# A change to a kernel

A Trainium2 kernel in raw Bass. Each change is traced through the code before it is run; then its result is given, and at the end why.

## The inputs

The reference program's inputs, by name, type and shape:

~~~text
x: float32 [16, 112, 256]
ctx_1024: float32 [16, 375, 256]
g_xattn: float32 [2]
g_ffn: float32 [2]
L0_xattn_ln_gamma: float32 [256]
L0_xattn_ln_beta: float32 [256]
L0_xattn_w_q: float32 [256, 1024]
L0_xattn_w_kv: float32 [256, 2048]
L0_xattn_w_out: float32 [1024, 256]
L0_xattn_b_out: float32 [256]
L0_xattn_gate: float32 [1]
L0_ffn_w_freq_real: float32 [256, 256]
L0_ffn_w_freq_imag: float32 [256, 256]
L0_ffn_bias: float32 [256]
L1_xattn_Wq: float32 [256, 256]
L1_xattn_bq: float32 [256]
L1_xattn_Wk: float32 [256, 256]
L1_xattn_bk: float32 [256]
L1_xattn_Wv: float32 [256, 256]
L1_xattn_bv: float32 [256]
L1_ffn_scale: float32 [256]
L1_ffn_gate_w: float32 [16, 256]
L1_ffn_gate_b: float32 [16]
L1_ffn_mlp1_w: float32 [16, 512, 256]
L1_ffn_mlp1_b: float32 [16, 512]
L1_ffn_mlp2_w: float32 [16, 256, 256]
L1_ffn_mlp2_b: float32 [16, 256]
~~~

## The kernel

This version passes the check below. Parts that the changes do not touch are left out, as marked.

~~~python
from contextlib import ExitStack
import numpy as np
import concourse.bass as bass
from concourse import mybir
F32 = mybir.dt.float32
F32R = mybir.dt.float32r
I32 = mybir.dt.int32
ALU = mybir.AluOpType
ACT = mybir.ActivationFunctionType
AX = mybir.AxisListType
B, TQ, D = 16, 112, 256
SK = 375
KT = D // 128
NH, DH = 16, 64
NP = NH // 2
INNER = NH * DH
KEYT, NKEY = 125, 3
SKE = SK + 1
NE, TOPK = 16, 4
# ... lines 20 to 32 left out
AB_WIDTH = 40
# ... lines 34 to 37 left out
XB, YB = 6, 10
# ... lines 39 to 51 left out
class Event:
    def __init__(self, handle, per, unit=1):
        self.handle, self.per, self.unit = handle, per, unit
    def wait_ge(self, eng, step, k, shift=0):
        n = step.off + shift
        fixed = (self.per * n + k) * self.unit
        if step.reg is None:
            if fixed > 0:
                eng.wait_ge(self.handle, fixed)
        else:
            eng.wait_ge(self.handle, step.reg * (self.per * self.unit) + fixed)
    def done(self, ins):
        ins.then_inc(self.handle, self.unit)
class Step:
    def __init__(self, reg, off, par, heads=True, tail=True, load=True):
        self.reg, self.off, self.par = reg, off, par
        self.heads, self.tail, self.load = heads, tail, load
# ... lines 69 to 74 left out
class Chain:
    def __init__(self, eng, semaphore):
        self.eng, self.semaphore, self.n = eng, semaphore, 0
    def __call__(self, ins):
        ins.then_inc(self.semaphore, 1)
        self.n += 1
    def wait_ge(self):
        self.eng.wait_ge(self.semaphore, self.n)
class Count:
    def __init__(self, handle):
        self.handle = handle
    def wait_ge(self, eng, n):
        if n > 0:
            eng.wait_ge(self.handle, n)
    def done(self, ins):
        ins.then_inc(self.handle, 1)
PERIOD = 2 * NP
BATCH = [Step(None, b, b % 2) for b in range(B)]
def due(slot, at):
    b, rest = divmod(slot - at, PERIOD)
    return BATCH[b] if rest == 0 and 0 <= b < B else None
# ... lines 96 to 100 left out
def build(nc, x, ctx, g_xattn, g_ffn, ln_gamma, ln_beta, w_q, w_kv, w_out, b_out, gate, w_re, w_im,
# ... lines 102 to 104 left out
    with top:
        def sb(name, shape, dt=F32, scope=top):
            return scope.enter_context(nc.sbuf_tensor(name, shape, dt))
        def sem(name):
            return top.enter_context(nc.semaphore(name))
        def event(name, per, unit=1):
            return Event(sem(name), per, unit)
        ident = sb("ident", [128, 128])
        earlier = sb("earlier", [128, NE, NE])
        ones = sb("ones", [128, 128], F32R)
        seen = sb("seen", [TQ, NE], F32R)
# ... lines 116 to 138 left out
        base = nc.dram_tensor("base", (B * TQ, D), F32).ap()
# ... lines 140 to 142 left out
        def load_expert(eng, n):
            (room, slot), e = ROOMS[n], TURN[n]
            at = room[:, slot * 1024:(slot + 1) * 1024]
# ... lines 146 to 157 left out
        def turn_half(eng, n, half, bank):
            room, slot = ROOMS[n]
            at = room[:, slot * 1024 + half * 512:slot * 1024 + (half + 1) * 512]
# ... lines 161 to 176 left out
        def weights_turned(eng, n):
            for half in range(2):
                c_wlo.wait_ge(eng, 2 * S_USE[n] + half - 1)
                c_wt.done(turn_half(eng, n, half, WB[half]))
        def weights_high(eng, n):
            for half in range(2):
                c_wt.wait_ge(eng, 2 * S_USE[n] + half + 1)
                c_whi.done(eng.activation(split_place(n, half, 0), WB[half][:, :], ACT.Copy))
        def weights_low(eng, n):
            for half in range(2):
                c_whi.wait_ge(eng, 2 * S_USE[n] + half + 1)
                c_wlo.done(eng.tensor_tensor(split_place(n, half, 1), WB[half][:, :],
                                             split_place(n, half, 0).bitcast(F32), ALU.subtract))
        program(nc, sb, event, sem, banks, ident, k_low, qx_lo, zeros, earlier, ones, seen, sel, tile_f, wkv, stage_w, tile_bufs,
# ... lines 191 to 194 left out
def program(nc, sb, event, sem, banks, ident, k_low, qx_lo, zeros, earlier, ones, seen, sel, tile_f, wkv, stage_w, tile_bufs,
            b1_r, w_e, zb, c_wt, c_wlo, turn_half, split_place, weights_turned, weights_high, weights_low, load_expert, base, entries,
# ... lines 197 to 200 left out
    with scope:
        def t(name, shape, dt=F32):
            return sb(name, shape, dt, scope)
        wkv_hi, wkv_lo = wkv
        wq = t("wq", [128, KT, INNER])
# ... lines 206 to 209 left out
        ctxT_hi[0] = t("ctxT_hi0", [128, KT, SKE], F32R)
        ctxT_lo[0] = t("ctxT_lo0", [128, KT, SKE], F32R)
        for n in (1, 2):
# ... lines 213 to 223 stand in the diff
        oT = t("oT", [128, NP, TQ])
        ctxT_hi[1] = t("ctxT_hi1", [128, KT, SKE], F32R)
        ctxT_lo[1] = t("ctxT_lo1", [128, KT, SKE], F32R)
        ctx_in[0] = t("ctx_in0", [128, NKEY, D])
# ... lines 228 to 235 left out
        negmax = t("negmax", [TQ, NH])
        rowsum = t("rowsum", [TQ, NH])
        rinv = t("rinv", [TQ, NH])
        ln_h = t("ln_h", [TQ, 12])
        xb0 = t("xb0", [128, D])
        qk_hi = t("qk_hi", [128, KT, TQ], F32R)
# ... lines 242 to 254 stand in the diff
        GAMMA, BETA, BQ, BK, RMS = range(5)
        row_rms = t("row_rms", [128, D])
        gbrow = t("gbrow", [128, NE])
        gt = t("gt", [128, 7])
        consts = t("consts", [128, 3])
        before = t("before", [TQ, TQ], F32R)
# ... lines 261 to 267 stand in the diff
        cmp_a = t("cmp_a", [TQ, NE, NE])
        cmp_b = t("cmp_b", [TQ, NE, NE])
# ... lines 270 to 278 left out
        at = t("at", [TQ, TOPK], I32)
        row = t("row", [TQ, D])
# ... lines 281 to 287 stand in the diff
        first, sums, plan = t("first", [TQ, NE]), t("sums", [TQ, 4]), t("plan", [TQ, 2])
        need = cmp_b
        onehot = t("onehot", [TQ, 2, NE])
        first_i, first_p_i = t("first_i", [TQ, 1], I32), t("first_p_i", [TQ, 1], I32)
# ... lines 292 to 297 stand in the diff
        KV = [ps_kv[:, n, :] for n in range(2)]
        OT = ps_ot[:, 0, :]
        TL = ps_ot[:, 1, :]
# ... lines 301 to 304 left out
        T, H, Y = S, PT, OT
# ... lines 306 to 311 left out
        s_b2 = sem("s_b2")
# ... lines 313 to 318 left out
        s_wkv_lo = [sem(f"s_wkv_lo{n}") for n in range(4)]
        s_su_pe = sem("s_su_pe")
# ... lines 321 to 327 stand in the diff
        f_z = [sem(f"f_z{n}") for n in range(YB)]
        f_zb = [sem(f"f_zb{n}") for n in range(B)]
# ... lines 330 to 336 left out
        e_x = event("e_x", 1, 16)
        e_ctx = event("e_ctx", 1, 16)
        kv_pe, kv_act, kv_dve = sem("kv_pe"), sem("kv_act"), sem("kv_dve")
        e_mv_h = event("e_mv_h", 1)
        e_rs_h = event("e_rs_h", 1)
        e_xn = event("e_xn", 1)
        f_q, f_k = sem("f_q"), [sem(f"f_k{n}") for n in range(2)]
        e_s = event("e_s", NP)
        e_max = event("e_max", NP)
        e_exp = event("e_exp", NH)
        e_rinv = event("e_rinv", NP)
        e_prob = event("e_prob", NP)
        e_pt_pe = event("e_pt_pe", NP)
# ... lines 350 to 355 stand in the diff
        e_tl_act = event("e_tl_act", 7)
        e_tl_dve = event("e_tl_dve", 6)
        e_mv_t = event("e_mv_t", 3)
        e_rs_t = event("e_rs_t", 3)
        e_n = event("e_n", 3)
        e_n3 = event("e_n3", 1)
        e_xb = event("e_xb", 3)
        e_bias1 = event("e_bias1", 1)
        e_gmax = event("e_gmax", 1)
        e_gexp = event("e_gexp", 1)
        e_route = event("e_route", 1)
        e_pool = event("e_pool", 1)
        e_mask = event("e_mask", 1)
        e_seen = event("e_seen", 1)
        e_sent = event("e_sent", 1)
        e_at = event("e_at", 1)
        scale_h = float(DH) ** -0.5
        scale_1 = float(D) ** -0.5
        PASSES = ((0, 0), (0, 1), (1, 0))
        HI_HI, HI_LO, LO_HI = (slice(at, at + NE) for at in (0, 32, 64))
# ... lines 376 to 383 stand in the diff
        KV_AT = (("v", 1, 0), ("x", 0, -5), ("k", 2, 1), ("q", 0, -3), ("r", 0, 36), ("k", 7, 10),
                 ("v", 3, 6), ("q", 1, 3), ("v", 4, 9), ("c", 0, -5), ("c", 1, -4), ("k", 5, 7),
                 ("k", 0, -3), ("v", 2, 2), ("e", 0, 39), ("k", 4, 5), ("v", 5, 10), ("k", 6, 9),
                 ("k", 3, 3), ("k", 1, -1), ("v", 0, -1))
        KV_ONCE = [("w", 2 * n + half, B - 1, at) for n, at in ON_KV.items() for half in range(2)]
# ... lines 389 to 394 left out
        AT_T0A = 19
        FIRST, LAST = AT_LN, PERIOD * (B - 1) + 56
# ... lines 397 to 403 stand in the diff
            own += [(BATCH[b], kind, n) for kind, n, b, at in KV_ONCE if PERIOD * b + at == slot]
            return [use for use in own if use[0]]
        AT_PLAN = {PLANNED[0]: tuple(range(41, 51)), PLANNED[1]: (40, 41, 41, 42, 42, 43, 43, 44, 44, 45)}
        AT_LIST_P, AT_LIST = 46, {PLANNED[0]: 52, PLANNED[1]: 47}
        KV_ORDER = [(kind, n, step.off) for slot in range(FIRST, LAST) for step, kind, n in kv_groups(slot)]
        KV_USE = {use: i for i, use in enumerate(KV_ORDER)}
        KV_HI, KV_LO, ONLY_DVE = [0], [0], "enpol"
        for kind, n, b in KV_ORDER:
            KV_HI.append(KV_HI[-1] + int(kind not in ONLY_DVE))
            KV_LO.append(KV_LO[-1] + int(kind != "x"))
        Q_MOVES, K_MOVES = 2 * 16, 2 * 16
        def queries(b, half):
            return Q_MOVES * (2 * b + half)
        def keys(b, p):
            return K_MOVES * ((NP * b + p) // 2)
        def use_of(step, kind, n):
            return KV_USE[kind, n, step.off]
# ... lines 421 to 427 left out
        ST_WK, ST_RE, ST_IM, ST_COS, ST_SIN, ST_NSIN, ST_A, ST_B = range(0, 8 * KT, KT)
# ... lines 429 to 440 left out
        def wait_turned(eng, n):
            if n in ON_S:
                c_wt.wait_ge(eng, 2 * S_USE[n] + 2)
            else:
                eng.wait_ge(kv_pe, use_of(BATCH[B - 1], "w", 2 * n + 1) + 1)
# ... lines 446 to 463 left out
        def _(eng):
# ... lines 465 to 475 left out
            def store_base(b):
                eng.wait_ge(kv_dve, KV_LO[use_of(BATCH[b], "e", 0) + 1])
                eng.dma_start(base[b * TQ:(b + 1) * TQ, :], base_row[:, :]).then_inc(f_base, 16)
# ... lines 479 to 495 left out
            def move(step, kind, n):
# ... lines 497 to 504 left out
                if kind == "k":
                    eng.wait_ge(kv_dve, KV_LO[use_of(step, kind, n) + 1])
# ... lines 507 to 510 left out
            STAGED = {4: (ST_WK, Wk1, ld_stage), 5: (ST_A, Wq1, ld_stage), 8: (ST_RE, w_re, ld_dft),
                      9: (ST_COS, dft[0], ld_dft), 10: (ST_IM, w_im, ld_dft), 11: (ST_SIN, dft[1], ld_dft),
                      12: (ST_NSIN, dft[2], ld_dft)}
            for g in range(FIRST, LAST_BODY + 13):
# ... lines 515 to 517 left out
                if g == -7:
                    e_xn.wait_ge(eng, BATCH[0], 1)
# ... lines 520 to 523 left out
                if g in STAGED:
                    at, w, sem_ = STAGED[g]
                    load(stage[:, at:at + KT, :], wide(w), sem_)
                if 13 <= g < 17:
                    rows_ = slice((g - 13) * 256, (g - 12) * 256)
# ... lines 529 to 546 left out
                if nx and nx.off >= 2:
                    e_xn.wait_ge(eng, BATCH[nx.off - 1], 1)
                    e_xb0.wait_ge(eng, BATCH[nx.off - 2], 1)
                    load_x(nx.off)
                nx = due(g, -16)
                if nx and nx.off >= 2:
                    eng.wait_ge(kv_pe, use_of(BATCH[nx.off - 1], "c", 0) + 1)
                    if nx.off >= 3:
                        e_tl.wait_ge(eng, BATCH[nx.off - 3], 8)
# ... lines 556 to 568 left out
            eng.wait_ge(kv_pe, max(use_of(BATCH[B - 1], "k", NP - 1), use_of(BATCH[B - 1], "v", 5)) + 1)
# ... lines 570 to 573 left out
            for k in range(TILES):
# ... lines 575 to 578 left out
                if k in (0, N_A):
                    eng.wait_ge(kv_dve, OWNED[plan_of(k)])
# ... lines 581 to 586 left out
                if k in PAD_AT:
                    eng.wait_ge(s_pad, 1)
                    eng.wait_ge(s_blank, 1)
# ... lines 590 to 594 left out
            eng.wait_ge(f_base, 16 * B)
            eng.dma_start(base_sb[0:TQ, :, :], base.rearrange("(b t) d -> t b d", t=TQ)).then_inc(f_base_in, 16)
# ... lines 597 to 611 left out
            for n in range(YB):
                eng.wait_ge(f_z[n], 16 * len(range(n, TILES, YB)))
            eng.wait_ge(f_out, 16 * B)
        @block.gpsimd
        def _(eng):
# ... lines 617 to 628 left out
            eng.affine_select(out=ident[:, :], in_=ident[:, :], compare_op=ALU.not_equal, fill=1.0,
                              base=0, pattern=[[-1, 128]], channel_multiplier=1).then_inc(s_ident, 1)
            def constants():
# ... lines 632 to 639 left out
                for c in range(TOPK):
                    eng.memset(choice[:, c:c + 1], float(c))
                eng.iota(region_i[:, :], pattern=[[REGION, NE]], base=0, channel_multiplier=0)
                eng.iota(small_i[:, 0:NE], pattern=[[TILE, NE]], base=TILE, channel_multiplier=0)
                eng.iota(small_i[:, NE:2 * NE], pattern=[[REGION // TILE, NE]], base=0, channel_multiplier=0)
                eng.iota(small_i[:, 2 * NE:2 * NE + 1], pattern=[[0, 1]], base=0, channel_multiplier=1
                         ).then_inc(s_zero, 1)
                eng.wait_ge(s_zero, 2)
                eng.tensor_copy(region[:, :], region_i[:, :])
# ... lines 649 to 657 stand in the diff
                                  base=0, pattern=[[1, NE], [-1, NE]], channel_multiplier=0).then_inc(s_zero, 1)
            def tail(g):
                tb = due(g, 21)
                if tb:
                    e_xb.done(eng.tensor_tensor(xb1[:, :], x1[:, :], rows[0:TQ, 1, :], ALU.add))
                tb = due(g, 22)
                if tb:
                    e_mv_t.wait_ge(eng, tb, 2)
                    e_rs_t.done(eng.tensor_tensor(ln_t[:, 9:10], ln_t[:, 8:9], consts[0:TQ, 0:1], ALU.pow))
                tb = due(g, 32)
# ... lines 668 to 674 stand in the diff
                    e_xb.done(eng.tensor_tensor(xm[:, :], xm[:, :], x3[:, :], ALU.add))
            def tail_end(g):
                tb = due(g, 19)
# ... lines 678 to 684 left out
                if tb:
                    e_mv_t.wait_ge(eng, tb, 3)
                    e_rs_t.done(eng.tensor_tensor(ln_t[:, 10:12], ln_t[:, 8:10],
                                                  consts[0:TQ, 0:1].broadcast_to([TQ, 2]), ALU.pow))
                tb = due(g, 34)
                if tb:
# ... lines 691 to 693 left out
                    e_n.wait_ge(eng, tb, 3)
                    for c in range(TOPK):
                        eng.tensor_scalar(entry[:, c, PLACE:PLACE + 1], tile_f[0:TQ, :], float(TOPK),
                                          float(tb.off * TQ * TOPK + c), ALU.mult, ALU.add)
                    e_sent.done(eng.tensor_tensor(row[:, :], tn[:, :], row_rms[0:TQ, :], ALU.mult))
                tb = due(g, 38)
                if tb:
                    eng.wait_ge(kv_dve, KV_LO[use_of(tb, "r", 0) + 1])
                    e_seen.done(eng.tensor_tensor(seen[:, :], seen[:, :].bitcast(F32), mask[:, :].bitcast(F32), ALU.add))
                for c in range(TOPK):
                    tb = due(g, AT_SEND[c])
                    if tb:
# ... lines 706 to 709 left out
                        eng.indirect_dma_start(
                            entries.rearrange("n (t k) -> (n t) k", k=2),
                            bass.IndirectOffsetOnAxis(at[:, c:c + 1], 0), entry[:, c, :], None
                            ).then_inc(f_sent, 16)
# ... lines 714 to 719 stand in the diff
                if g == AT_ZEROS:
                    eng.memset(zeros, 0.0).then_inc(s_fill, 1)
                if g == AT_FILL:
                    eng.wait_ge(s_su, len(SETUP))
                    eng.memset(filler[:, :, :], 0.0)
                    eng.iota(filler_i[:, :], pattern=[[1, 2 * TILE]], base=PLACES, channel_multiplier=2 * TILE
# ... lines 726 to 728 left out
            def tile(k):
                j = k - 6
                if 0 <= j < TILES:
                    n = ORDER[j]
                    eng.wait_ge(kv_dve, listed_by(j))
                    c_yb.wait_ge(eng, j + 1)
                    eng.indirect_dma_start(places[:, :], bass.IndirectOffsetOnAxis(place_i[:, n:n + 1], 0),
                                           ysb[:, j % YB, :], None).then_inc(f_z[j % YB], 16)
            def lists(g):
                if g == PERIOD * PLANNED[1] + AT_LIST_P:
                    eng.wait_ge(s_plan, 2)
                    eng.wait_ge(kv_pe, use_of(BATCH[PLANNED[0]], "l", 0) + 1)
                    eng.wait_ge(f_sent, 16 * TOPK * B)
# ... lines 742 to 757 left out
            for g in range(FIRST, LAST):
# ... lines 759 to 761 left out
                nx = due(g, AT_LN)
                if nx:
                    e_mv_h.wait_ge(eng, nx, 1)
                    e_rs_h.done(eng.tensor_tensor(ln_h[:, 9:10], ln_h[:, 8:9], consts[0:TQ, 0:1], ALU.pow))
# ... lines 766 to 771 stand in the diff
                        e_rinv.wait_ge(eng, st, p + 1)
                        e_prob.done(eng.tensor_tensor(
                            prob[0:TQ, p % 2, :, :], prob[0:TQ, p % 2, :, :],
                            rinv[:, 2 * p:2 * p + 2].unsqueeze(2).broadcast_to([TQ, 2, SK]), ALU.mult))
# ... lines 776 to 807 left out
        def _(eng):
# ... lines 809 to 814 left out
            def split(n):
                eng.wait_ge(ld_wkv[n], 16)
                eng.activation(w_kv_part(wkv_hi, n), w_kv_part(w_kv_in, n), ACT.Copy).then_inc(s_wkv, 1)
            def projection(step, kind, n):
# ... lines 819 to 823 left out
                if kind == "x":
                    for k in range(KT):
                        ins = eng.activation(xnT[:, k, :], bank[:, k * TQ:(k + 1) * TQ], ACT.Identity,
                                             bias=cols[:, BETA, k:k + 1], scale=cols[:, GAMMA, k:k + 1])
                if kind == "r":
                    eng.activation(rT[HI_HI, :], bank[0:NE, 0:TQ], ACT.Copy)
                    ins = eng.activation(rT[HI_LO, :], bank[0:NE, 0:TQ], ACT.Copy)
                if kind == "w":
                    if n == 2 * 1:
                        e_xb0.wait_ge(eng, BATCH[B - 1], 1)
                    ins = eng.activation(split_place(n // 2, n % 2, 0), bank[:, :], ACT.Copy)
                if kind == "c":
                    ins = eng.activation(ctxT_hi[step.par][:, n, 0:SK], bank[:, 0:SK], ACT.Copy)
                if kind == "q":
                    for head in range(2):
                        own = slice(64 * head, 64 * head + 64)
                        ins = eng.activation(
                            qx_hi[own, head, n * NP // 2:(n + 1) * NP // 2, :].rearrange("p a t -> p (a t)"),
                            bank[own, 0:NP // 2 * TQ], ACT.Copy, scale=scale_h)
                if kind == "k":
# ... lines 844 to 851 stand in the diff
                e_pt_pe.wait_ge(eng, st, p - 1)
                for half in range(2):
                    h = 2 * p + half
                    e_exp.done(eng.activation(prob[0:TQ, p % 2, half, :], S[0:TQ, half, 0:SK], ACT.Exp,
                                              bias=negmax[:, h:h + 1], accum_out=rowsum[:, h:h + 1]))
            def normed(tb, n):
                e_tl.wait_ge(eng, tb, n + 1)
                e_tl_act.done(eng.activation(nT[:, :, :].rearrange("p k t -> p (k t)"),
                                             TL[:, 0:KT * TQ], ACT.Copy, scale=-0.5))
            def tail(g):
                tb = due(g, 22)
# ... lines 863 to 902 left out
            def tile(k):
# ... lines 904 to 912 left out
                if 0 <= j < TILES:
                    n = ORDER[j]
                    eng.wait_ge(kv_dve, listed_by(j))
                    c_y.wait_ge(eng, j + 1)
                    if j >= YB:
                        eng.wait_ge(f_z[j % YB], 16 * (j // YB))
                    c_yb.done(eng.activation(ysb[:, j % YB, :], Y[:, 0:D], ACT.Copy,
                                             scale=weight[:, n:n + 1]))
            for g in range(FIRST, LAST):
# ... lines 922 to 929 left out
                if g == 20:
                    eng.wait_ge(ld_b1, 32)
# ... lines 932 to 946 stand in the diff
                    for step, kind, n in kv_groups(g):
                        projection(step, kind, n)
                    for p in range(NP):
                        st = due(g, AT_S[p])
                        if st:
                            exponents(st, p)
                    for p in range(NP):
                        st = due(g, AT_PT[p])
                        if st:
                            e_pt_pe.wait_ge(eng, st, p + 1)
                            e_o.wait_ge(eng, st, p)
                            e_pt_hi.done(eng.activation(
                                pT_hi[:, :, :, :].rearrange("p h k t -> p h (k t)"),
                                PT[0:KEYT, :, 0:NKEY * TQ], ACT.Copy))
                    tail_end(g)
                else:
                    for p in range(NP):
# ... lines 964 to 974 stand in the diff
                        if st:
                            exponents(st, p)
                    for p in range(NP):
                        st = due(g, AT_PT[p])
                        if st:
                            e_pt_pe.wait_ge(eng, st, p + 1)
                            e_o.wait_ge(eng, st, p)
                            e_pt_hi.done(eng.activation(
                                pT_hi[:, :, :, :].rearrange("p h k t -> p h (k t)"),
                                PT[0:KEYT, :, 0:NKEY * TQ], ACT.Copy))
                    for k in SLOT_TILES.get(g - LAST_BODY, ())[:1]:
# ... lines 986 to 989 left out
                if g - LAST_BODY in S_AT:
# ... lines 991 to 999 left out
        def _(eng):
            ch, ct = Chain(eng, s_ch), Chain(eng, s_ct)
            eng.memset(qx_lo[64:128, :, :, :].bitcast(F32), 0.0).then_inc(s_low, 1)
            def setup(n):
                eng.wait_ge(s_su_pe, n + 1)
                at = {0: ST_WK, 1: ST_A, 4: ST_A, 5: ST_B}.get(n)
                if n in (0, 1):
                    ins = eng.tensor_copy(stage[:, at:at + KT, :].rearrange("p k n -> p (k n)"), TL[:, :])
                if n == 2:
                    eng.tensor_copy(nT[:, :, :], cols[:, BQ, :].unsqueeze(2).broadcast_to([128, KT, TQ]))
                    ins = eng.tensor_scalar(wqk[:, :, :].rearrange("p k n -> p (k n)"), TL[:, :],
                                            scale_1, None, ALU.mult)
                if n == 3:
                    eng.tensor_scalar(qbk[:, :], TL[:, 0:KT], scale_1, None, ALU.mult)
                    eng.tensor_copy(kbq[:, :], TL[:, KT:2 * KT])
                    for m in range(HT):
                        half = slice(m * 128, (m + 1) * 128)
# ... lines 1017 to 1021 left out
                    ins = eng.tensor_copy(gwT[:, :, :].rearrange("p k n -> p (k n)"),
                                          TL[:, AT_GW:AT_GW + KT * NE])
                if n in (4, 5):
                    ins = eng.tensor_scalar(stage[:, at:at + KT, :].rearrange("p k n -> p (k n)"),
                                            TL[:, :], 1.0 / D, None, ALU.mult)
                if n == 6:
                    ins = eng.tensor_copy(fmix[:, :, :].rearrange("p k n -> p (k n)"), TL[:, :])
                ins.then_inc(s_su, 1)
            def projection(step, kind, n):
# ... lines 1031 to 1037 left out
                if kind == "r":
                    eng.tensor_tensor(rT[LO_HI, :], bank[0:NE, 0:TQ], rT[HI_HI, :].bitcast(F32), ALU.subtract)
                    ins = eng.tensor_tensor(pos[:, :], bank[0:TQ, 256:256 + NE], region[:, :], ALU.add)
                if kind == "n":
                    ins = eng.tensor_copy(n_e[:, :], bank[0:TQ, 0:NE])
                if kind == "o":
                    which = PLANNED.index(step.off)
                    own = slice((TILE_A, TILE_B)[which], (TILE_B, TILE_P)[which])
# ... lines 1046 to 1048 left out
                    ins = eng.tensor_copy(owner_i[:, 2 * which * AB_WIDTH:2 * (which + 1) * AB_WIDTH],
                                          bank[0:1, 0:2 * AB_WIDTH])
                if kind == "l":
                    which = PLANNED.index(step.off)
                    own = slice((TILE_A, TILE_B)[which], (TILE_B, TILE_P)[which])
                    wide = (N_A, N_B)[which]
                    eng.tensor_copy(place_i[:, own], bank[:, 0:wide])
                    ins = eng.tensor_copy(weight[:, own], bank[:, wide:2 * wide])
                if kind == "p":
                    eng.tensor_copy(place_i[:, TILE_P:TILES], bank[:, PLACE * N_P:(PLACE + 1) * N_P])
# ... lines 1059 to 1066 stand in the diff
                                            split_place(n // 2, n % 2, 0).bitcast(F32), ALU.subtract)
                if kind == "c":
                    ins = eng.tensor_tensor(ctxT_lo[step.par][:, n, 0:SK], bank[:, 0:SK],
                                            ctxT_hi[step.par][:, n, 0:SK].bitcast(F32), ALU.subtract)
                if kind == "q":
                    for head in range(2):
                        own = slice(64 * head, 64 * head + 64)
                        pairs = slice(n * NP // 2, (n + 1) * NP // 2)
                        ins = eng.scalar_tensor_tensor(
# ... lines 1076 to 1078 left out
                            ALU.subtract)
                if kind == "k":
                    if keys(step.off, n):
                        eng.wait_ge(f_k[n % 2], keys(step.off, n))
# ... lines 1083 to 1091 stand in the diff
                chain.wait_ge()
                chain(eng.bn_aggr(at[:, 6:8], at[:, 0:6]))
                chain.wait_ge()
# ... lines 1095 to 1099 left out
            def ahead(g):
                nx = due(g, AT_LN)
# ... lines 1102 to 1106 left out
                nx = due(g, AT_XN)
# ... lines 1108 to 1149 left out
            def tail(g):
# ... lines 1151 to 1176 left out
                if tb:
# ... lines 1178 to 1180 left out
                    eng.wait_ge(kv_dve, KV_LO[use_of(tb, "r", 0) + 1])
# ... lines 1182 to 1256 left out
            def make_plan(tb, n):
                early = tb.off == PLANNED[0]
                if n == 0:
                    wide_sum(full[:, :], over(n_e[:, :]), along(steps[:, :]), ALU.is_ge)
                    if not early:
                        ct(eng.tensor_tensor(todo[:, :], n_e[:, :], region[:, :], ALU.add))
                        ct.wait_ge()
                        eng.tensor_copy(pad_i[:, :], todo[:, :]).then_inc(s_pad, 1)
# ... lines 1265 to 1267 left out
                if n == 1 and not early:
                    eng.wait_ge(s_pad, 1)
# ... lines 1270 to 1277 left out
                    eng.tensor_copy(first_p_i[:, :], sums[:, 0:1]).then_inc(s_plan, 1)
# ... lines 1279 to 1301 left out
                if n == 7:
                    ct(eng.tensor_scalar(plan[:, 0:1], sums[:, 1:2], NE - 1.0, None, ALU.min))
                    ct(eng.tensor_scalar(sums[:, 2:3], sums[:, 1:2], NE - 0.5, NONE - float(SURE[1] - N_A),
                                         ALU.is_ge, ALU.mult))
                    ct.wait_ge()
                    ct(eng.scalar_tensor_tensor(sums[:, 3:4], sums[:, 0:1], tile_f[0:TQ, :], sums[:, 2:3], ALU.add,
                                                ALU.add))
                    ct.wait_ge()
                if n == 8:
                    ct(eng.tensor_scalar(plan[:, 1:2], sums[:, 3:4], float(NONE), float(TILE), ALU.min, ALU.mult))
                    ct.wait_ge()
                    eng.tensor_copy(first_i[:, :], sums[:, 3:4]).then_inc(s_plan, 1)
                if n == 9 and early:
                    ct(eng.tensor_scalar(take[:, :], span[:, 0, :], -1.0, float(N_A), ALU.mult, ALU.add))
                    ct.wait_ge()
                    ct(eng.scalar_tensor_tensor(take[:, :], take[:, :], 0.0, full[:, :], ALU.max, ALU.min))
                    ct.wait_ge()
                if n == 9 and not early:
# ... lines 1320 to 1329 stand in the diff
                x, s, own = turns(k)
                if x or s:
                    c_hi.wait_ge(eng, k + 1)
                    c_lo.done(eng.tensor_tensor(tT_lo[:, k % 2, own], T[:, k % 2, own],
                                                tT_hi[:, k % 2, own].bitcast(F32), ALU.subtract))
# ... lines 1335 to 1344 left out
            for g in range(FIRST, LAST):
# ... lines 1346 to 1363 left out
                if g == AT_B2:
                    eng.wait_ge(ld_w, 16 * N_W)
                    eng.wait_ge(s_zero, 3)
                    ch(eng.tensor_copy(b2[HI_HI, :], base_row[0:NE, :]))
                    eng.tensor_copy(b2[LO_HI, :], base_row[0:NE, :])
                    ch.wait_ge()
                    eng.tensor_tensor(b2[HI_LO, :], base_row[0:NE, :], b2[HI_HI, :].bitcast(F32), ALU.subtract
                                      ).then_inc(s_b2, 1)
                tail_first(g)
                for p in range(NP):
                    st = due(g, AT_S[p])
                    if st:
                        e_s.wait_ge(eng, st, p + 1)
                        e_max.done(eng.tensor_reduce(negmax[:, 2 * p:2 * p + 2], S[0:TQ, :, 0:SK], AX.X,
                                                     ALU.max, negate=True))
                for p in range(NP):
                    st = due(g, AT_S[p] + 1)
                    if st:
                        e_exp.wait_ge(eng, st, 2 * p + 2)
# ... lines 1383 to 1388 stand in the diff
                        e_pt_hi.wait_ge(eng, st, p + 1)
                        e_pt_lo.done(eng.tensor_tensor(
                            pT_lo[:, :, :, :].rearrange("p h k t -> p h (k t)"),
                            PT[0:KEYT, :, 0:NKEY * TQ],
                            pT_hi[:, :, :, :].bitcast(F32).rearrange("p h k t -> p h (k t)"),
                            ALU.subtract))
                for step, kind, n in kv_groups(g):
                    projection(step, kind, n)
                for k in SLOT_TILES.get(g - LAST_BODY, ())[:1]:
# ... lines 1398 to 1401 left out
                if g - LAST_BODY in S_AT:
                    weights_low(eng, S_AT[g - LAST_BODY])
                for tb in (BATCH[b] for b in PLANNED):
# ... lines 1405 to 1421 left out
        def _(eng):
# ... lines 1423 to 1475 left out
            def projection(step, kind, n):
# ... lines 1477 to 1484 left out
                if kind == "e":
                    eng.wait_ge(kv_dve, KV_LO[use_of(step, "r", 0) + 1])
                    if step is ZERO:
                        eng.wait_ge(s_b2, 1)
# ... lines 1489 to 1492 left out
                if kind == "k" and n == 0:
                    eng.wait_ge(kv_dve, KV_LO[use_of(step, "c", 1) + 1])
# ... lines 1495 to 1499 left out
                if kind == "v" and n % NKEY == 0 and step is ZERO:
                    eng.wait_ge(s_wkv_lo[2 + n // NKEY], 1)
                if use >= 2:
                    if KV_ORDER[use - 2][0] not in ONLY_DVE:
                        eng.wait_ge(kv_act, KV_HI[use - 1])
                    if KV_ORDER[use - 2][0] != "x":
                        eng.wait_ge(kv_dve, KV_LO[use - 1])
# ... lines 1507 to 1561 left out
                if kind == "v":
                    j, half = n % NKEY, n // NKEY
# ... lines 1564 to 1568 left out
            def out_projection(tb, pairs):
                e_oT.wait_ge(eng, tb, pairs[-1] + 1)
# ... lines 1571 to 1574 left out
            def tail(tb, n):
# ... lines 1576 to 1584 left out
                if n in (1, 3, 9):
                    e_n.wait_ge(eng, tb, {1: 1, 3: 2, 9: 3}[n])
# ... lines 1587 to 1629 left out
            def load_experts(k):
                n = FULL_AT[k] - plan_of(k) * N_A
                if n % GROUP == 0:
                    which = plan_of(k)
                    if n == 0:
                        eng.wait_ge(kv_dve, OWNED[which])
# ... lines 1636 to 1642 left out
            def tile(k):
                x, s, own = turns(k)
                if k == 0:
                    c_wlo.wait_ge(eng, 2 * len(ON_S))
                    eng.wait_ge(kv_dve, KV_LO[use_of(BATCH[B - 1], "w", 2 * max(ON_KV) + 1) + 1])
# ... lines 1648 to 1692 left out
            for g in range(FIRST, LAST):
# ... lines 1694 to 1696 left out
                for p in range(NP):
                    st = due(g, AT_S[p])
                    if st:
                        eng.wait_ge(f_q, queries(st.off, p // 4) + Q_MOVES)
                        if p % 4 == 0:
                            eng.wait_ge(kv_dve, KV_LO[use_of(st, "q", p // 4) + 1])
# ... lines 1703 to 1728 left out
                for n, at, last_at in T_LATE:
                    tb = also(g, at, last_at)
                    if tb:
                        tail(tb, n)
                tb = due(g, AT_T0A)
# ... lines 1734 to 1738 left out
                for p in range(NP):
                    st = due(g, AT_O[p])
                    if st:
# ... lines 1742 to 1756 stand in the diff
                        e_exp.wait_ge(eng, BATCH[B - 1], NH)
                    weights_turned(eng, S_AT[g - LAST_BODY])
                for k in SLOT_TILES.get(g - LAST_BODY, ())[1:]:
# ... lines 1760 to 1762 left out
            eng.wait_ge(kv_dve, KV_LO[len(KV_ORDER)])
# ... lines 1764 to 1795 left out
~~~

## The check

Each version is built for the chip and then run in the instruction-level simulator with its race detector on. The run must end, and the outputs must be finite and agree with the reference within bounds. A version can fail by a data race, a semaphore race, a deadlock, NaN or inf, wrong values, a read of memory that it has not written, or a refusal by the build. The simulator fills memory that was never written with NaN and refuses most reads of bytes that still belong to an earlier tile.

## Change 1, to the kernel above

~~~diff
--- before.py
+++ after.py
@@ -213,11 +213,10 @@
             ctx_in[n] = t(f"ctx_in{n}", [128, NKEY, D])
         kx = t("kx", [128, NP, 2, SKE], F32R)
         qx_hi = t("qx_hi", [128, 2, NP, TQ], F32R)
-        v_hi = t("v_hi", [128, NKEY, INNER], F32R)
-        v_lo = t("v_lo", [128, NKEY, INNER], F32R)
+        vx = t("vx", [128, NKEY, NH, 2, DH], F32R)
         prob = t("prob", [128, 2, 2, SK])
-        pT_hi = t("pT_hi", [KEYT, 2, NKEY, TQ], F32R)
-        pT_lo = t("pT_lo", [KEYT, 2, NKEY, TQ], F32R)
+        pTx = t("pTx", [KEYT, 2, 2, NKEY, TQ], F32R)
+        pT_hi, pT_lo = (pTx[:, n, :, :, :] for n in range(2))
         wo = t("wo", [128, NP, D])
         with ExitStack() as place:
             base_sb = sb("base_sb", [128, B, D], F32, place)
@@ -242,13 +241,14 @@
         qk_lo = t("qk_lo", [128, KT, TQ], F32R)
         prob1 = t("prob1", [TQ, SK])
         prob1T = t("prob1T", [KEYT, NKEY, TQ])
+        numbers = prob1T[0:TQ, :, :].rearrange("p k t -> p (k t)")
+        number_i, done_by = numbers[:, 0:12 * YB].bitcast(I32), numbers[:, 12 * YB:24 * YB]
         region_i = t("region_i", [TQ, NE], I32)
         small_i = t("small_i", [128, 3 * NE], I32)
         xb1 = xb2 = t("xb12", [TQ, D])
         x1 = x2 = x3 = t("x123", [TQ, D])
         n1 = n2 = tn = t("n12t", [TQ, D])
         n3 = prob1[:, 0:D]
-        base_row = t("base_row", [TQ, D])
         gwT = t("gwT", [128, KT, NE])
         b2 = t("b2", [128, D], F32R)
         cols = t("cols", [128, 5, KT])
@@ -261,7 +261,7 @@
         region = t("region", [TQ, NE])
         choice = t("choice", [TQ, TOPK])
         ln_t = t("ln_t", [TQ, 14])
-        xm = t("xm", [TQ, D])
+        base_row = xm = t("xm", [TQ, D])
         nT = t("nT", [128, KT, TQ])
         sm1 = t("sm1", [TQ, 8])
         gl = t("gl", [TQ, NE])
@@ -281,7 +281,6 @@
         entry = t("entry", [TQ, TOPK, 2])
         steps = t("steps", [TQ, NE])
         e_tiles = t("e_tiles", [TQ, NE])
-        done_by = t("done_by", [TQ, YB, 12])
         n_e, full, take, todo = (t(name, [TQ, NE]) for name in ("n_e", "full", "take", "todo"))
         span = t("span", [TQ, 2, NE])
         past = t("past", [TQ, 2, NE])
@@ -292,6 +291,8 @@
         done_i, pad_i = t("done_i", [TQ, YB], I32), t("pad_i", [TQ, NE], I32)
         place_i, plan_p = t("place_i", [128, TILES], I32), t("plan_p", [TQ, 1])
         weight = t("weight", [128, TILES])
+        o_sum = t("o_sum", [64, 2, TQ])
+        o_add = t("o_add", [128, TQ])
         filler = stage_w[:, 0:4 * TILE].rearrange("p (n k) -> p n k", k=2)
         filler_i = stage_w[:, 6 * TILE:8 * TILE].bitcast(I32)
         ps_kv, S, PT, ps_ot = banks
@@ -321,7 +322,7 @@
         s_su = sem("s_su")
         s_sel = sem("s_sel")
         s_fill, f_filled, f_spare, f_zero = sem("s_fill"), sem("f_filled"), sem("f_spare"), sem("f_zero")
-        s_pad, s_blank = sem("s_pad"), sem("s_blank")
+        s_pad, s_blank, s_numbers = sem("s_pad"), sem("s_blank"), sem("s_numbers")
         s_plan, f_list, f_list_p = sem("s_plan"), [sem(f"f_list{n}") for n in range(2)], sem("f_list_p")
         f_bias, f_base, f_base_in = sem("f_bias"), sem("f_base"), sem("f_base_in")
         f_x = [sem(f"f_x{n}") for n in range(XB)]
@@ -350,6 +351,7 @@
         e_pt_hi = event("e_pt_hi", NP)
         e_pt_lo = event("e_pt_lo", NP)
         e_o = event("e_o", NP)
+        e_o_act, e_o_sum = event("e_o_act", NP), event("e_o_sum", NP)
         e_oT = event("e_oT", NP)
         e_xb0 = event("e_xb0", 1)
         e_tl = event("e_tl", 11)
@@ -376,8 +378,8 @@
         ctxT = (ctxT_hi, ctxT_lo)
         qx = (qx_hi, qx_lo)
         qk = (qk_hi, qk_lo)
-        vv = (v_hi, v_lo)
-        pT = (pT_hi, pT_lo)
+        v_heads = vx[:, :, :, :, :].rearrange("p k h j d -> p k j h d")
+        O_ALL = OT[:, 0:4 * TQ].rearrange("p (h j t) -> p h j t", h=2, j=2)
         AT_S = [2 * p for p in range(NP)]
         AT_PT = [2 * p + 3 for p in range(NP)]
         AT_O = [2 * p + 4 for p in range(NP)]
@@ -397,7 +399,7 @@
         LAST_BODY = PERIOD * (B - 1)
         AT_ZEROS, AT_FILL, AT_BIAS, AT_B2 = 5, 20, 24, 24
         AT_SEND = (41, 42, 43, 44)
-        AT_BLANK = LAST_BODY + 24
+        AT_BLANK, AT_NUMBERS = LAST_BODY + 24, LAST_BODY + 38
         ZERO = BATCH[0]
         def kv_groups(slot):
             own = [(due(slot, at), kind, n) for kind, n, at in KV_AT]
@@ -649,9 +651,6 @@
                 eng.tensor_copy(steps[:, :], small_i[0:TQ, 0:NE])
                 eng.tensor_copy(e_tiles[:, :], small_i[0:TQ, NE:2 * NE])
                 eng.tensor_copy(tile_f[:, :], small_i[:, 2 * NE:2 * NE + 1])
-                for n in range(YB):
-                    for j in range(12):
-                        eng.memset(done_by[:, n, j:j + 1], float(n + YB * j))
                 eng.affine_select(out=before[:, :], in_=before[:, :].bitcast(F32), compare_op=ALU.is_gt, fill=0.0,
                                   base=0, pattern=[[1, TQ]], channel_multiplier=-1)
                 eng.affine_select(out=earlier[:, :, :], in_=earlier[:, :, :], compare_op=ALU.is_gt, fill=0.0,
@@ -668,7 +667,9 @@
                 if tb:
                     e_n3.wait_ge(eng, tb, 1)
                     if tb.off:
-                        eng.wait_ge(kv_dve, KV_LO[KV_USE["e", 0, tb.off - 1] + 1])
+                        eng.wait_ge(f_base, 16 * tb.off)
+                    else:
+                        eng.wait_ge(s_b2, 1)
                     e_pool.done(eng.tensor_tensor(xm[:, :], n3[:, :],
                                                   gt[0:TQ, 6:7].broadcast_to([TQ, D]), ALU.mult))
                     e_pool.wait_ge(eng, tb, 1)
@@ -714,6 +715,11 @@
                         eng.indirect_dma_start(
                             rows_by_expert[:, :], bass.IndirectOffsetOnAxis(at[:, c:c + 1], 0), row[:, :], None
                             ).then_inc(f_sent_rows, 16)
+                if g == AT_NUMBERS:
+                    e_n.wait_ge(eng, BATCH[B - 1], 3)
+                    eng.iota(number_i, pattern=[[1, 12 * YB]], base=0, channel_multiplier=0).then_inc(s_numbers, 1)
+                    eng.wait_ge(s_numbers, 1)
+                    eng.tensor_copy(done_by, number_i).then_inc(s_numbers, 1)
                 if g == AT_BLANK:
                     e_tl_dve.wait_ge(eng, BATCH[B - 1], 1)
                     eng.memset(xb0[:, :], 0.0).then_inc(s_blank, 1)
@@ -766,6 +772,11 @@
                 for k in SLOT_TILES.get(g - LAST_BODY, ()):
                     tile(k)
                 tail(g)
+                for p in range(NP):
+                    st = due(g, AT_O[p] + 1)
+                    if st:
+                        e_o_sum.wait_ge(eng, st, p + 1)
+                        e_oT.done(eng.tensor_tensor(oT[:, p, :], oT[:, p, :], o_add[:, :], ALU.add))
                 for p in range(NP):
                     st = due(g, AT_S[p] + 1)
                     if st:
@@ -844,8 +855,9 @@
                     eng.activation(kx[:, n, 0, :], bank[:, 0:SKE], ACT.Copy)
                     ins = eng.activation(kx[0:64, n, 1, :], bank[64:128, 0:SKE], ACT.Copy)
                 if kind == "v":
-                    ins = eng.activation(v_hi[0:KEYT, n % NKEY, n // NKEY * 512:(n // NKEY + 1) * 512],
-                                         bank[0:KEYT, :], ACT.Copy)
+                    heads = slice(n // NKEY * NP, (n // NKEY + 1) * NP)
+                    ins = eng.activation(v_heads[0:KEYT, n % NKEY, 0, heads, :],
+                                         bank[0:KEYT, :].rearrange("p (h d) -> p h d", d=DH), ACT.Copy)
                 ins.then_inc(kv_act, 1)
             def exponents(st, p):
                 e_max.wait_ge(eng, st, p + 1)
@@ -932,15 +944,6 @@
                 if g in AT_SPLIT:
                     split(AT_SPLIT.index(g))
                 if g % 2 == 0:
-                    for p in range(NP):
-                        st = due(g, AT_O[p] + 1)
-                        if st:
-                            e_o.wait_ge(eng, st, p + 1)
-                            for half in range(2):
-                                rows_ = slice(64 * half, 64 * half + 64)
-                                last = eng.activation(oT[rows_, p, :], OT[rows_, half * TQ:(half + 1) * TQ],
-                                                      ACT.Copy)
-                            e_oT.done(last)
                     tail(g)
                     for k in SLOT_TILES.get(g - LAST_BODY, ())[:1]:
                         tile(k)
@@ -964,11 +967,12 @@
                         st = due(g, AT_O[p] + 1)
                         if st:
                             e_o.wait_ge(eng, st, p + 1)
+                            e_oT.wait_ge(eng, st, p)
+                            eng.activation(o_sum[:, :, :], O_ALL[64:128, :, 0, :], ACT.Copy)
                             for half in range(2):
-                                rows_ = slice(64 * half, 64 * half + 64)
-                                last = eng.activation(oT[rows_, p, :], OT[rows_, half * TQ:(half + 1) * TQ],
+                                last = eng.activation(oT[64 * half:64 * half + 64, p, :], O_ALL[0:64, half, 1, :],
                                                       ACT.Copy)
-                            e_oT.done(last)
+                            e_o_act.done(last)
                     tail(g)
                     for p in range(NP):
                         st = due(g, AT_S[p])
@@ -1059,8 +1063,6 @@
                     ins = eng.tensor_copy(weight[:, TILE_P:TILES], bank[:, WEIGHT * N_P:(WEIGHT + 1) * N_P])
                 if kind == "e":
                     e_xb.wait_ge(eng, step, 3)
-                    if step.off:
-                        eng.wait_ge(f_base, 16 * step.off)
                     ins = eng.tensor_tensor(base_row[:, :], bank[0:TQ, 0:D], xm[:, :], ALU.add)
                 if kind == "w":
                     ins = eng.tensor_tensor(split_place(n // 2, n % 2, 1), bank[:, :],
@@ -1083,9 +1085,10 @@
                     ins = eng.tensor_tensor(k_low[:, n % 2, :], bank[:, 0:SKE],
                                             kx[:, n, 0, :].bitcast(F32), ALU.subtract)
                 if kind == "v":
-                    at = slice(n // NKEY * 512, (n // NKEY + 1) * 512)
-                    ins = eng.tensor_tensor(v_lo[0:KEYT, n % NKEY, at], bank[0:KEYT, :],
-                                            v_hi[0:KEYT, n % NKEY, at].bitcast(F32), ALU.subtract)
+                    heads = slice(n // NKEY * NP, (n // NKEY + 1) * NP)
+                    ins = eng.tensor_tensor(v_heads[0:KEYT, n % NKEY, 1, heads, :],
+                                            bank[0:KEYT, :].rearrange("p (h d) -> p h d", d=DH),
+                                            v_heads[0:KEYT, n % NKEY, 0, heads, :].bitcast(F32), ALU.subtract)
                 ins.then_inc(kv_dve, 1)
             def stats(chain, src, at):
                 chain(eng.bn_stats(at[:, 0:6], src))
@@ -1320,10 +1323,10 @@
                     ct(eng.tensor_scalar(sums[:, 0:1], span[:, 1, NE - 1:NE], float(N_A + N_P),
                                          float(N_A + B_FIRST + N_P), ALU.add, ALU.max))
                     ct.wait_ge()
-                    ct(eng.tensor_tensor(done_by[:, :, :], sums[:, 0:1].unsqueeze(2).broadcast_to([TQ, YB, 12]),
-                                         done_by[:, :, :], ALU.is_gt))
-                    ct.wait_ge()
-                    ct(eng.tensor_reduce(span[:, 0, 0:YB], done_by[:, :, :], AX.X, ALU.add))
+                    eng.wait_ge(s_numbers, 2)
+                    ct(eng.tensor_tensor(done_by, sums[:, 0:1].broadcast_to([TQ, 12 * YB]), done_by, ALU.is_gt))
+                    ct.wait_ge()
+                    ct(eng.tensor_reduce(span[:, 0, 0:YB], done_by.rearrange("p (j n) -> p n j", n=YB), AX.X, ALU.add))
                     ct.wait_ge()
                     eng.tensor_scalar(done_i[:, :], span[:, 0, 0:YB], 16.0, None, ALU.mult).then_inc(s_plan, 1)
             def tile(k):
@@ -1383,6 +1386,15 @@
                         e_rinv.done(eng.reciprocal(rinv[:, 2 * p:2 * p + 2], rowsum[:, 2 * p:2 * p + 2]))
                 ahead(g)
                 tail(g)
+                for p in range(NP):
+                    st = due(g, AT_O[p] + 1)
+                    if st:
+                        e_o_act.wait_ge(eng, st, p + 1)
+                        e_oT.wait_ge(eng, st, p)
+                        for half in range(2):
+                            last = eng.tensor_tensor(o_add[64 * half:64 * half + 64, :], O_ALL[0:64, half, 0, :],
+                                                     o_sum[:, half, :], ALU.add)
+                        e_o_sum.done(last)
                 for p in range(NP):
                     st = due(g, AT_PT[p])
                     if st:
@@ -1742,15 +1754,12 @@
                         if p % 4 == 0:
                             eng.wait_ge(kv_dve, KV_LO[use_of(st, "v", p // 4 * NKEY + NKEY - 1) + 1])
                         e_pt_lo.wait_ge(eng, st, p + 1)
-                        e_oT.wait_ge(eng, st, p)
-                        n = 0
-                        for i, j in PASSES:
+                        e_o_sum.wait_ge(eng, st, p)
+                        for half in range(2):
                             for k in range(NKEY):
-                                n += 1
-                                last = eng.matmul(OT[:, 0:2 * TQ].rearrange("p (h t) -> p h t", t=TQ),
-                                                  vv[i][0:KEYT, k, p * 128:(p + 1) * 128],
-                                                  pT[j][:, :, k, :], start=(n == 1),
-                                                  stop=(n == NKEY * len(PASSES)))
+                                last = eng.matmul(O_ALL[:, half, :, :],
+                                                  vx[0:KEYT, k, 2 * p + half, :, :].rearrange("p j d -> p (j d)"),
+                                                  pTx[:, :, half, k, :], start=(k == 0), stop=(k == NKEY - 1))
                         e_o.done(last)
                 if g - LAST_BODY in S_AT:
                     if g - LAST_BODY == min(S_AT):
~~~

### Trace

1. Hunks in order.
- `v_hi`/`v_lo` merge into `vx` [128,3,16,2,64]; `pT_hi`/`pT_lo` become views of `pTx` [125,2,2,3,112].
- `number_i` and `done_by` alias `prob1T`; the own tiles of `base_row` and `done_by` go; `base_row` aliases `xm`.
- New tiles `o_sum` [64,2,112] and `o_add` [128,112]; new `s_numbers`, `e_o_act`, `e_o_sum`.
- Views `v_heads` and `O_ALL` (448 columns of `OT`); `AT_NUMBERS` = 240+38 = 278.
- GpSimd: the `done_by` memsets go; the `xm` write waits on `f_base` or `s_b2`; iota and copy into `done_by`; an add into `oT` that raises `e_oT`.
- ScalarE: the "v" copy goes into `v_heads`; the even-slot `oT` block is removed; the odd-slot block is rewritten and raises `e_o_act`.
- VectorE: the "e" group drops its `f_base` wait; "v" low half; the plan uses the flat `done_by`; the `o_add` sums raise `e_o_sum`.
- TensorE: two accumulation groups of three matmuls per pair, waiting on `e_o_sum`.

2. Matmul shapes and values. `lhsT` is `vx[0:125,k,2p+half]` as [125,128], columns (hi 0-63, lo 64-127). The moving operand `pTx[:, :, half, k, :]` is [125,2,112], (p hi, p lo). The output `O_ALL[:, half]` has 224 columns; both halves take 448 ≤ 512, one bank.
Partitions 0-63, j=0 hold v_hi·p_hi; partitions 0-63, j=1 hold v_hi·p_lo; partitions 64-127, j=0 hold v_lo·p_hi. `oT` gets hi·lo, `o_sum` gets lo·hi, `o_add` = hi·hi + `o_sum`, and GpSimd adds `oT + o_add`. These are the three terms of `PASSES`. Head 2p+half lands on rows 64·half, as before.

3. Does the second `start=True` spoil half 0? The Trainium skill, "PSUM — Partial Sum Buffer", states that a first matmul clears the written-bits of the bank but not the data, and that matmuls complete in program order. Half 0 finishes k=0..2 before half 1 starts, and no later matmul adds to columns 0-223 before the next `start`. The data stands.

4. "v" writes. For n=4: k=1, `heads` = 8..16, bank [125,512] as 8×64. This matches the old columns 512-1024. Only rows 0:125 are written and only 0:125 are read. The subtract has one PSUM input and one SBUF input, which is legal. The views `pT_hi`/`pT_lo` keep (h,k,t) with (k t) contiguous at 336, so the rearrange holds.

5. Removed even block. `AT_O[p]+1` = 2p+5 is odd and `PERIOD` = 16 is even, so `due` fired only for odd g. The removed block never emitted anything, and no waits go with it.

6. The chain for global pair q = 8b+p. TensorE (slot 2p+4) waits `e_o_sum` ≥ q. ScalarE waits `e_o` ≥ q+1 and `e_oT` ≥ q. VectorE waits `e_o_act` ≥ q+1 and `e_oT` ≥ q. GpSimd waits `e_o_sum` ≥ q+1.
- q=0: the two waits with value 0 are skipped.
- q=8 (b=1, p=0): TensorE needs 8, the last pair of batch 0.
- q=127: the values end at 128.
Bank `OT`: ScalarE reads, then VectorE after `e_o_act`, then TensorE rewrites after `e_o_sum`, so no two engines overlap on it. `e_o_act` rides on the last activation of a FIFO queue.
`o_sum` is overwritten at q only after `e_oT` ≥ q, which follows `e_o_sum` ≥ q, the end of VectorE's read. `o_add` is overwritten only after `e_oT` ≥ q, the end of GpSimd's read. GpSimd's read of `oT` follows `e_o_act` through `e_o_sum`.

7. Is `oT[:, p]` overwritten while `out_projection` of the previous batch reads it? The write follows `e_o` for pair p of the next batch, raised by a matmul. The issue slots of `out_projection` are left out. The wait `e_o` is unchanged, and `out_projection` still waits on `e_oT`, now raised by the final add.

8. Partition shifts. The VectorE add reads PSUM from partition 0 and `o_sum` from partition 0, and writes from 0 or 64. It has a single SBUF input, so the two-quadrant hang does not arise. GpSimd's add uses SBUF only, with all operands on partitions 0-127. The ScalarE copies shift by 64, between quadrant-aligned starts.

9. Deadlock from the longer chain? In slot g = 2p+5, GpSimd runs `tail(g)`, then the add, then `e_prob` for a later pair (`AT_S+1` is odd). The add waits on VectorE's sum of slot g, which follows VectorE's `tail(g)`. VectorE's tail may wait on GpSimd's `tail(g)` or earlier, which precede the add. A wait on GpSimd's `tail_end(g)` in the same slot would close a cycle; those lines of the VectorE tail are left out. ScalarE's block comes first in its odd slot and needs only `e_o` from slot g−1 and `e_oT` from slot g−2. TensorE at g+1 needs the VectorE sum of slot g. All printed edges point to earlier or same-slot-earlier work.

10. `xm` as `base_row`. Batch b: GpSimd writes `xm` at slot 16b+32, and VectorE's "e" at 16b+39 waits `e_xb` ≥ 3(b+1) and adds in place with identical access patterns. `store_base(b)` waits `kv_dve` and reads it. GpSimd's write for b+1 at 16b+48 waits `f_base` ≥ 16(b+1), which covers the store and, through it, the "e" add.
Can two stores share `f_base` in flight? Store b+1 needs "e" of b+1, which needs GpSimd's write, which waited for store b in full. One is in flight at a time, so the count is unambiguous. The dropped VectorE wait is implied by `e_xb`. The slot of `store_base` on the sync queue is left out; it must now come before anything depending on slot 16b+48.

11. First batch. `base_row[0:NE]` stages the bias for `b2` at slot 24. GpSimd's first write at slot 32 waits `s_b2` ≥ 1, raised by the last VectorE read in `AT_B2`, which comes after both copies on that queue. The load into `base_row` is covered by `ld_w` before those reads.

12. `done_by` in `prob1T`. The view has 336 columns; 0:120 and 120:240 fit. The iota gives j·10+n at flat index j·10+n, and "p (j n) -> p n j" reproduces the old n+YB·j. Both ranges are written before any read under the new names.
The iota at slot 278 waits `e_n` ≥ 48, the third norm of batch 15, which comes late in that batch's tail, after the single-head attention. The readers of `prob1T` are left out. The copy waits `s_numbers` ≥ 1, and VectorE's step 9 (slot 16·`PLANNED[1]`+45, 285 for batch 15) waits ≥ 2. Each value has one source. LAST = 296, so slot 278 is reached.

13. Space. `vx` and `pTx` equal their parts. Removed: 1024 + 480 bytes. Added: 896 + 448 bytes. The net is −160 bytes per partition.

14. Weighing. No printed line shows a certain fault. The riskiest new accesses are GpSimd's write to `xm` against the store DMA, closed by `eng.wait_ge(f_base, 16 * tb.off)`, and the reuse of bank `OT`, closed by `e_o_sum.wait_ge(eng, st, p)`. Remaining possibilities, in order: a cycle through the left-out tails or the sync queue, a race on `prob1T`, and a later reuse of `OT` as `Y`. The forecast is a pass.

Verdict before the run: it passes the check (chance of passing: 66 in 100).

### Result

The version passed the check.

## Why change 1 passed

A near version failed with a data race:

~~~text
RaceCondition: Serialization hazard (Pool instruction with Q7 core 4 writing SBUF partitions 64-79 then Pool instruction with Q7 core 0 writing SBUF partitions 64-79): the earlier instruction is Pool instruction #56 and engine Pool is only synchronized with Pool instructions through #54 when the current instruction issues; two Q7 cores both reading, or both writing, the same 16 SBUF partitions at the same time can corrupt data and hang the Pool engine (seen on trn2 hardware). Make the Pool engine wait for the earlier instruction's completion before it issues the current one.
Earlier instruction:
[cut]
~~~

From that version to this one:

~~~diff
--- before.py
+++ after.py
@@ -293,5 +293,5 @@
         weight = t("weight", [128, TILES])
         o_sum = t("o_sum", [64, 2, TQ])
-        o_add = t("o_add", [64, 2, TQ])
+        o_add = t("o_add", [128, TQ])
         filler = stage_w[:, 0:4 * TILE].rearrange("p (n k) -> p n k", k=2)
         filler_i = stage_w[:, 6 * TILE:8 * TILE].bitcast(I32)
@@ -777,8 +777,5 @@
                     if st:
                         e_o_sum.wait_ge(eng, st, p + 1)
-                        for half in range(2):
-                            last = eng.tensor_tensor(oT[64 * half:64 * half + 64, p, :], o_sum[:, half, :],
-                                                     o_add[:, half, :], ALU.add)
-                        e_oT.done(last)
+                        e_oT.done(eng.tensor_tensor(oT[:, p, :], oT[:, p, :], o_add[:, :], ALU.add))
                 for p in range(NP):
                     st = due(g, AT_S[p] + 1)
@@ -973,5 +970,8 @@
                             e_oT.wait_ge(eng, st, p)
                             eng.activation(o_sum[:, :, :], O_ALL[64:128, :, 0, :], ACT.Copy)
-                            e_o_act.done(eng.activation(o_add[:, :, :], O_ALL[0:64, :, 1, :], ACT.Copy))
+                            for half in range(2):
+                                last = eng.activation(oT[64 * half:64 * half + 64, p, :], O_ALL[0:64, half, 1, :],
+                                                      ACT.Copy)
+                            e_o_act.done(last)
                     tail(g)
                     for p in range(NP):
@@ -1391,5 +1391,9 @@
                     if st:
                         e_o_act.wait_ge(eng, st, p + 1)
-                        e_o_sum.done(eng.tensor_tensor(o_sum[:, :, :], O_ALL[0:64, :, 0, :], o_sum[:, :, :], ALU.add))
+                        e_oT.wait_ge(eng, st, p)
+                        for half in range(2):
+                            last = eng.tensor_tensor(o_add[64 * half:64 * half + 64, :], O_ALL[0:64, half, 0, :],
+                                                     o_sum[:, half, :], ALU.add)
+                        e_o_sum.done(last)
                 for p in range(NP):
                     st = due(g, AT_PT[p])
~~~

The place most open to breaking is the new final sum into `oT`, whose two heads sit on rows 0-63 and 64-127 while the three partial products leave PSUM on 64 partitions. This version makes every shift between partitions on ScalarE and VectorE: `o_sum[:, :, :]` from `O_ALL[64:128, :, 0, :]`, `oT[64 * half:64 * half + 64, p, :]` and `o_add[64 * half:64 * half + 64, :]`. GpSimd gets one instruction, `eng.tensor_tensor(oT[:, p, :], oT[:, p, :], o_add[:, :], ALU.add)`, with all operands starting at partition 0, so core k works on partitions 16k to 16k+15.

The near version looped over `half` on GpSimd, and for half 1 wrote `oT` rows 64-127 from `o_add[:, half, :]` of shape [64, 2, TQ]. Cores count from the operand's start partition, so core 0 wrote partitions 64-79. The message states the deciding rule: two Q7 cores writing the same 16 partitions, here core 4 then core 0, need a completion wait between the instructions. The earlier instruction, #56, is cut; it is likely a GpSimd write starting at partition 0 that spans 64-79. The Trainium skill, "GPSIMD Engine Reference", agrees that consecutive Pool instructions are no barrier between cores. The hazard is real on trn2; this version on a chip is not run.

The trace in hindsight. Step 8 decided it: GpSimd's add has "all operands on partitions 0-127". The step gave the fact without the Q7 core rule that makes it matter, and step 14 ranked `xm` and bank `OT` as riskier.

Step 6 miscounts: at q=0 three waits have value 0 and are skipped, not two, namely TensorE's on `e_o_sum` and ScalarE's and VectorE's on `e_oT`. Step 8 overstates the ScalarE shifts: the copy into `oT` for half 0 stays on partitions 0-63. Neither slip bears on the result.

Steps 7, 9, 10, 11 and 12 rested on left-out lines: the slots of `out_projection`, VectorE's tail, the slot of `store_base`, the bias load under `ld_w`, and the readers of `prob1T`; step 12 also took `PLANNED[1]` as batch 15. In the simulator the result settles the doubts of step 14: no cycle through the tails or the sync queue, no race on `prob1T`, none on `OT` reused as `Y`.

To carry over. When a change adds a GpSimd compute instruction that writes a partition slice, count the Q7 cores from the operand's start partition and compare them with the cores of the neighbouring GpSimd instructions. If two different cores write, or read, the same 16 partitions, look for a completion wait between the two instructions.
